# A change to a kernel

A Trainium2 kernel in Tile. Each change is traced through the code before it is run; then its result is given, and at the end why.

## The inputs

From the reference program:

~~~python
kernel_name = 'mk_gnn_preln_d1_gnn_r8_0cdbfd'
_drawn_inputs = setup_inputs
def setup_inputs(seed: int=0):
    np.random.seed(seed)
    _w = jnp.asarray
    def _rec_inputs():
        import jax
        import jax.numpy as jnp
        _gk = jax.random.key(seed)
        x = -0.0008691 + 1 * jax.random.normal(jax.random.fold_in(_gk, 1), (6250, 128), jnp.float32)
        _s = jax.random.randint(jax.random.fold_in(_gk, 2), (100000,), 0, 6250, jnp.int32)
        _d = jax.random.randint(jax.random.fold_in(_gk, 3), (100000,), 0, 6250, jnp.int32)
        _loop = jnp.arange(6250, dtype=jnp.int32)
        src = jnp.concatenate([_s, _d, _loop])
        dst = jnp.concatenate([_d, _s, _loop])
        _o = jnp.argsort(dst, stable=True)
        src = src[_o]
        dst = dst[_o]
        return (x, src, dst)
    x, src, dst = _rec_inputs()
    def _L0_gnn_setup():
        import jax, jax.numpy as jnp
        import numpy as np
        N_NODES = 1250
        N_EDGES = 80000
        IN_CH = 128
        OUT_CH = 128
        key = jax.random.key(seed)
        k1, k2, k3, k4 = jax.random.split(key, 4)
        x = jax.random.normal(k1, (N_NODES, IN_CH), dtype=jnp.float32)
        edge_index = jax.random.randint(k2, (2, N_EDGES), 0, N_NODES, dtype=jnp.int64)
        bound = 1.0 / np.sqrt(2 * IN_CH)
        W = jax.random.uniform(k3, (OUT_CH, 2 * IN_CH), dtype=jnp.float32, minval=-bound, maxval=bound)
        b = jax.random.uniform(k4, (OUT_CH,), dtype=jnp.float32, minval=-bound, maxval=bound)
        return {'x': x, 'W': W, 'b': b, 'edge_index': edge_index}
    _L0_gnn_all = _L0_gnn_setup()
    _L0_gnn_in = {k: v for k, v in _L0_gnn_all.items() if k in ('W', 'b')}
    del _L0_gnn_all
    return {'x': x, 'src': src, 'dst': dst, 'L0_gnn_W': _L0_gnn_in['W'], 'L0_gnn_b': _L0_gnn_in['b']}
def setup_inputs(seed=0):
    import zlib
    import numpy as np
    out = dict(_drawn_inputs(seed))
    spreads = {}
    factors = {}
    for name, (base, spread) in spreads.items():
        noise = np.random.default_rng([zlib.crc32(name.encode()), seed]).standard_normal(out[name].shape)
        drawn = base * np.exp(spread * noise) if base else spread * noise
        out[name] = jnp.asarray(drawn.astype(out[name].dtype))
    for name, factor in factors.items():
        out[name] = (out[name] * factor).astype(out[name].dtype)
    return out
~~~

## The kernel

This version passes the check below. Parts that the changes do not touch are left out, as marked.

~~~python
import math
from contextlib import ExitStack
import concourse.bass as bass
import concourse.tile as tile
from concourse import mybir
from concourse.masks import make_identity
F32 = mybir.dt.float32
F32R = mybir.dt.float32r
BF16 = mybir.dt.bfloat16
F16 = mybir.dt.float16
I32 = mybir.dt.int32
I16 = mybir.dt.int16
AF = mybir.ActivationFunctionType
ALU = mybir.AluOpType
PSUM = bass.MemoryType.PSUM
DRAM = bass.MemoryType.DRAM
P = 128
FMAX = float.fromhex("0x1.fffffep+127")
FMAXR = float.fromhex("0x1.ffep+127")
VMAX = 1.0e30
WMAX = 1.0e30
EPS = 1e-5
MAGIC = 12582912.0
L = 125
LD = 49
WIN = 1792
NBLK = WIN // P
REST = 512
PT = 411
NS = 432
POS = 44
U = 8
GB = 5
TL = 10
PL = TL // 2
SLOTS = 4
MID = 62
ONE = 50
SQ = 64
WN = 14
def divisor_near(n, target, most):
    return min((d for d in range(1, most + 1) if n % d == 0), key=lambda d: abs(d - target))
def gnn_kernel(tc, x, src, dst, W, b, out):
    nc = tc.nc
    N, C = x.shape
    E = src.shape[0]
    Q = N // L
    assert C == P and Q * L == N and Q <= ONE and P * LD >= N and E >= WIN
    SB = divisor_near(E, max(math.isqrt(E), 1 + E // 400), 2048)
    NB = E // SB
    assert NB <= 512
    NG = NS // U
    assert NS % U == 0
    GQ = 10
    LASTD = N - (P - 1) * LD
    PARTS = ((0, 112), (112, L))
    deg = E / N
    near = [min(max(round((P * i + P / 2) / deg - WN / 2), 0), LD - WN) for i in range(NBLK)]
    XD = LD - 3 * P * NBLK * 2 // (4 * C)
    V = nc.vector
    G_ = nc.gpsimd
    A_ = nc.scalar
    T_ = nc.tensor
    def at(ap, offset, pattern):
        return bass.AP(tensor=ap.tensor, offset=ap.offset + offset, ap=pattern)
    def gather(o, table, idx):
        G_.indirect_dma_start(out=o, out_offset=None, in_=table,
                              in_offset=bass.IndirectOffsetOnAxis(ap=idx, axis=0))
    with ExitStack() as ctx:
        const = ctx.enter_context(tc.tile_pool(name="const", bufs=1))
        dram = ctx.enter_context(tc.tile_pool(name="dram", bufs=1, space=DRAM))
        Bt = dram.tile([N + 1, C], F32, name="Bt")
        XA = dram.tile([N, C], F32, name="XA")
        ZC = 257
        NZ = -(-(PT * (P - 1) + NS) // (P * ZC))
        ODD = NZ * P * ZC
        assert ODD >= P * REST
        Lt = dram.tile([2 * ODD, 1], F32, name="Lt")
        Sz = dram.tile([2 * Q - 1, P], F16, name="Sz")
        Sm = dram.tile([2 * Q - 1, P], F16, name="Sm")
        So = dram.tile([2, P], F16, name="So")
        M = dram.tile([P * (NS + 1), C], F32, name="M")
        M_v = M.rearrange("(k p) c -> p k c", p=P)
        bad = const.tile([1, 1], I32, name="bad")
        ident = const.tile([P, P], F32, name="ident")
        wT = const.tile([P, 2 * C], F32, name="wT")
        bb = const.tile([L, C], F32, name="bb")
        eps = const.tile([L, 1], F32, name="eps")
        with ExitStack() as body:
            body.enter_context(tc.manual_schedule())
            keep = body.enter_context(tc.tile_pool(name="keep", bufs=1))
            identb = keep.tile([P, P], BF16, name="identb")
            nid = keep.tile([P, P], F32R, name="nid")
            Bp = keep.tile([L + 1, 2, Q, C], F32R, name="Bp")
            Sel = keep.tile([P, Q, P], F16, name="Sel")
            acc = keep.tile([P, Q * (L + 1)], F32, name="acc")
            IQ = keep.tile([P, Q, NBLK], BF16, name="IQ")
            IW = keep.tile([P, WN, NBLK], BF16, name="IW")
            IL = keep.tile([P, LD, NBLK], BF16, name="IL")
            T3 = keep.tile([P, 3, P, NBLK], BF16, name="T3")
            TQ, TD, TV = (T3[:, i] for i in range(3))
            Vb = [keep.tile([P, 512], F16, name=f"Vb{i}") for i in range(2)]
            Vsq = keep.tile([P, 512], F32, name="Vsq")
            zero = keep.tile([P, 2 * ZC], BF16, name="zero")
            rows = keep.tile([P, GB, U, C], F32, name="rows")
# ... lines 106 to 110 left out
            HX = keep.tile([P, Q * C], F32, name="HX")
            hx16 = HX.bitcast(BF16)
            lists = keep.tile([P, WIN // 2 + REST], F32, name="lists")
            ridx, slim = lists[:, :NS].bitcast(I32), lists[:, NS:2 * NS]
            sdl = lists[:, WIN // 2:]
            badc = keep.tile([P, 24], F32, name="badc")
            ones = keep.tile([P, P], F32, name="ones")
            nbias = keep.tile([P, LD + 1], F32, name="nbias")
            ends = keep.tile([P, LD + 1], F32, name="ends")
            has = keep.tile([P, LD], F32, name="has")
            part = keep.tile([P, LD], F32, name="part")
            S0 = keep.tile([P, 1], F32, name="S0")
            last_e = keep.tile([P, LD], I32, name="last_e")
            lane = keep.tile([P, 1], F32, name="lane")
            shift_c = keep.tile([P, 3], F32, name="shift_c")
# ... lines 126 to 129 left out
            SLOT = (P + 2 * WN) * NBLK
            NLP = P // 2
            def build(u):
                o = (u % SLOTS) * SLOT
                OHQ = hx16[:, o:o + P * NBLK].rearrange("p (q b) -> p q b", b=NBLK)
# ... lines 135 to 138 left out
                OHD = hx16[:, o:o + 2 * w * NBLK].rearrange("p (l w b) -> p l w b", w=w, b=NBLK)
                hots[u] = [OHQ, OHD]
                iw = IW if w == WN else IL
                def over(T, n):
                    return T[:, 2 * u:2 * u + 2].rearrange("p l (o b) -> p l o b", o=1).to_broadcast([P, 2, n, NBLK])
                def cmp_q(a, z):
                    iq = IQ[:, a:z].rearrange("p (o q) b -> p o q b", o=1).to_broadcast([P, 2, z - a, NBLK])
                    oh = at(OHQ, a * NBLK, [list(OHQ.ap[0]), [SQ * NBLK, 2], [NBLK, z - a], [1, NBLK]])
                    V.tensor_tensor(oh, over(TQ, z - a), iq, ALU.is_equal)
                def cmp_d():
                    i = iw.rearrange("p (o w) b -> p o w b", o=1).to_broadcast([P, 2, w, NBLK])
                    V.tensor_tensor(OHD, over(TD, w), i, ALU.is_equal)
                def mul_d():
                    V.tensor_tensor(OHD, OHD, over(TV, w), ALU.mult)
                return [cmp_d, mul_d, lambda: cmp_q(0, 25), lambda: cmp_q(25, Q)]
            def mats(u, b0, b1, ps_v):
                t, lp = divmod(u, PL)
                n = cols[t]
                if lp == 0 and b0 == 0:
                    pvs[t] = ps_v[0].tile([P, 512], F32, name=ps_v[1])
                    T_.matmul(pvs[t][:, :n], zero[:, :P], zero[:, :n], start=True, stop=True)
                OHQ, OHD = hots[u]
# ... lines 161 to 166 left out
            def values(t, a, z):
                z = min(z, cols[t] // (2 * LD))
                pv, v, f = (m[:, :cols[t]].rearrange("q (p l d) -> q l p d", l=2, d=LD) for m in (pvs[t], Vb[t % 2], Vsq))
                for l in range(2):
                    r = slice(SQ * l, SQ * l + Q)
                    A_.activation(f[SQ:SQ + Q, l, a:z], pv[r, l, a:z], AF.Square, bias=shift_c[r, 1:2])
                    A_.activation(v[:Q, l, a:z], pv[r, l, a:z], AF.Identity, bias=shift_c[r, 0:1])
                w = slice(a * 2 * LD, z * 2 * LD)
                A_.activation(Vb[t % 2][SQ:SQ + Q, w], Vsq[SQ:SQ + Q, w], AF.Identity, bias=shift_c[SQ:SQ + Q, 2:3])
            Gt = [None] * NG
            state = {"gathered": 0, "ran": 0, "prev": None}
            def gather_group():
                i = state["gathered"]
                state["gathered"] = i + 1
                G = rows[:, i % GB]
                Gt[i] = G
                for j in range(U):
                    k = i * U + j
                    gather(G[:, j], Bt[:, :], ridx[:, k:k + 1])
            def stream_step():
# ... lines 187 to 191 left out
                G = Gt[i]
# ... lines 193 to 198 left out
            def more_rows(to):
                while True:
                    if state["gathered"] < NG and state["ran"] > (state["gathered"] - GB) * U + U:
                        gather_group()
                        continue
                    if state["ran"] < min(to, NS, state["gathered"] * U):
                        stream_step()
                        continue
                    break
            with ExitStack() as pre:
                pool = pre.enter_context(tc.tile_pool(name="pre", bufs=1))
                ps_d = pre.enter_context(tc.tile_pool(name="ps_d", bufs=1, space=PSUM))
                ps_t = pre.enter_context(tc.tile_pool(name="ps_t", bufs=2, space=PSUM))
                ps_m = pre.enter_context(tc.tile_pool(name="ps_m", bufs=2, space=PSUM))
                dup_ = ps_d.tile([P, 4, 512], F32, name="dup").rearrange("p b n -> p (b n)")
                dup, spare = dup_[:, :WIN], dup_[:, WIN:]
                lasts_i = pool.tile([1, NB], I32, name="lasts_i")
                with nc.allow_non_contiguous_dma(reason="one element of each block"):
                    A_.dma_start(lasts_i, at(dst, SB - 1, [[E, 1], [SB, NB]]))
                w_sb = pool.tile([P, 2 * C], F32, name="w_sb")
                nc.sync.dma_start(w_sb, W)
                nc.sync.dma_start(bb, at(b, 0, [[0, L], [1, C]]))
                bsrc = pool.tile([33, C], F32, name="bsrc")
# ... lines 222 to 226 left out
                xs = HX[:L].rearrange("l (q c) -> l q c", c=C)
                def load_x(q0):
                    for p0, p1 in PARTS:
                        nc.sync.dma_start(xs[p0:p1, q0:q0 + GQ], x_l[p0:p1, q0:q0 + GQ])
                def after(e, a, q0):
                    e.tensor_copy(xs[:1, q0, :1], a[:1, :1])
                    if a.shape[0] == P:
                        e.tensor_copy(xs[96:L, q0, :1], a[96:L, :1])
                    load_x(q0)
# ... lines 236 to 241 left out
                thr = pool.tile([P, 1], F32, name="thr")
                KA = pool.tile([P, 64 + WIN], I16, name="KA")
                KB = pool.tile([P, 64 + WIN], I16, name="KB")
                negr = pool.tile([1, C], F32, name="negr")
                odd_i = pool.tile([P, 1], I32, name="odd_i")
                odd = pool.tile([P, 1], F32, name="odd")
                tri = pool.tile([P, P], F32, name="tri")
                rows_ = pool.tile([1, 4, P], F16, name="rows")
                crow = pool.tile([1, 2, P], F32, name="crow")
                shifts = pool.tile([P, 3], F32, name="shifts")
                onesb = pool.tile([P, 1], BF16, name="onesb")
                kk = sdl
                G_.iota(thr, pattern=[[1, 1]], base=0, channel_multiplier=LD, allow_small_or_imprecise_dtypes=True)
                G_.memset(ones, 1.0)
                make_identity(nc, ident)
                G_.memset(eps, EPS)
                G_.memset(zero, 0.0)
                G_.memset(negr, -FMAXR)
                G_.iota(odd_i, pattern=[[1, 1]], base=0, channel_multiplier=1)
                G_.iota(crow[:, 0], pattern=[[1, P]], base=-MID, channel_multiplier=0, allow_small_or_imprecise_dtypes=True)
                G_.iota(rows_[:, 0], pattern=[[2, P]], base=1 - 2 * MID, channel_multiplier=0,
                        allow_small_or_imprecise_dtypes=True)
                G_.memset(rows_[:, 1], -1.0)
                for i, v in enumerate((-0.5 * LD - 0.5, -0.25 * (LD * LD - 1), float(-L))):
                    G_.memset(shifts[:, i:i + 1], v)
                G_.iota(lane, pattern=[[1, 1]], base=0, channel_multiplier=1, allow_small_or_imprecise_dtypes=True)
                for i, v in enumerate((float(L - MID), L - MID + 0.5, -0.25)):
                    G_.memset(shift_c[:, i:i + 1], v)
                G_.memset(onesb, 1.0)
                G_.iota(IQ, pattern=[[1, Q], [0, NBLK]], base=0, channel_multiplier=0, allow_small_or_imprecise_dtypes=True)
                G_.iota(IL, pattern=[[1, LD], [0, NBLK]], base=1, channel_multiplier=0, allow_small_or_imprecise_dtypes=True)
                V.memset(badc, 0.0)
                V.memset(KA[:, :64], -1.0)
                V.memset(KB[:, :64], -1.0)
                V.tensor_copy(identb, ident)
                V.tensor_tensor(crow[:, 0], crow[:, 0], crow[:, 0], ALU.mult)
                V.tensor_scalar(crow[:, 0], crow[:, 0], -1.0, 1.0, op0=ALU.mult, op1=ALU.add)
                V.tensor_scalar(crow[:, 1], crow[:, 0], -2047.0, -2048.0, op0=ALU.is_lt, op1=ALU.mult)
                V.tensor_tensor(rows_[:, 3], crow[:, 0], crow[:, 1], ALU.subtract)
                V.tensor_copy(rows_[:, 2], crow[:, 1])
                nidb = pool.tile([P, P], BF16, name="nidb")
                V.tensor_scalar_mul(nid, ident, -1.0)
                V.tensor_scalar_mul(nidb, ident, -1024.0)
                V.tensor_scalar(odd_i, odd_i, 1, None, op0=ALU.bitwise_and)
                V.tensor_scalar(odd, odd_i, float(ODD), None, op0=ALU.mult)
                lasts_f = eqs[1][:1].bitcast(F32)[:, :NB]
                A_.copy(lasts_f, lasts_i)
                p = ps_m.tile([P, 512], F32, name="pm")
                T_.matmul(p[:, :NB], ones[:1, :], lasts_f, start=True, stop=True)
                junk = eqs[0]
                below = pool.tile([P, 1], F32, name="below")
                below_i = pool.tile([P, 1], I32, name="below_i")
                within = pool.tile([P, 1], F32, name="within")
                begin = pool.tile([P, 1], F32, name="begin")
                begin_i = pool.tile([P, 1], I32, name="begin_i")
                V.tensor_scalar(junk[:, :NB], p[:, :NB], thr, None, op0=ALU.is_lt, op1=ALU.add, accum_out=below)
                V.tensor_scalar_min(below, below, float(NB - 1))
                V.tensor_copy(below_i, below)
                blk = swin[:, :SB]
                gather(blk, dst.rearrange("(b s) -> b s", s=SB), below_i[:, 0:1])
                big = pool.tile([P, WIN], F32, name="big")
                blk_f = big[:, :SB]
                stats = pool.tile([L, Q, 6], F32, name="stats")
                mv = pool.tile([L, Q, 2], F32, name="mv")
                rstd = pool.tile([L, Q], F32, name="rstd")
                nmr = pool.tile([L, Q], F32, name="nmr")
                def moments(q0, q1):
                    for q in range(q0, q1):
                        V.bn_stats(stats[:, q], xs[:, q])
                    for q in range(q0, q1):
                        V.bn_aggr(mv[:, q], stats[:, q])
                def roots(q0, q1):
                    A_.activation(rstd[:, q0:q1], mv[:, q0:q1, 1], AF.Sqrt, bias=eps)
                def scales(q0, q1):
                    r = rstd[:, q0:q1]
                    V.reciprocal(r, r)
                    V.scalar_tensor_tensor(nmr[:, q0:q1], mv[:, q0:q1, 0], -1.0, r, op0=ALU.mult, op1=ALU.mult)
                w12 = pool.tile([P, C], F32, name="w12")
                bsel = pool.tile([P, L], F32R, name="bsel")
                brow = pool.tile([P, 2 * C], F32R, name="brow")
                whi = pool.tile([P, 2 * C], F32R, name="whi")
                wlo = pool.tile([P, 2 * C], F32R, name="wlo")
                V.tensor_sub(w12, w_sb[:, :C], w_sb[:, C:])
                p = ps_m.tile([P, 512], F32, name="pm")
                T_.transpose(p[:, :C], w_sb[:, C:], ident)
                T_.transpose(p[:, C:2 * C], w12, ident)
                A_.copy(whi, p[:, :2 * C])
                A_.copy(wT, p[:, :2 * C])
                V.memset(bsel.bitcast(F32), 0.0)
                V.memset(brow.bitcast(F32), 0.0)
                for r in (0, 32):
                    V.memset(bsel[r:r + 1].bitcast(F32), 1.0)
                    A_.copy(brow[r:r + 1, C:], bsrc[r:r + 1])
                V.tensor_tensor(wlo, wT, whi.bitcast(F32), ALU.subtract)
                V.tensor_tensor(brow[32:33, C:], bsrc[32:33], brow[32:33, C:].bitcast(F32), ALU.subtract)
                moments(0, GQ)
                roots(0, GQ)
                V.tensor_copy(blk_f, blk)
                after(V, blk_f[:1], GQ)
                V.tensor_scalar(junk[:, :SB], blk_f, thr, None, op0=ALU.is_lt, op1=ALU.add, accum_out=within)
                V.scalar_tensor_tensor(begin, below, float(SB), within, op0=ALU.mult, op1=ALU.add)
                V.tensor_scalar_min(begin, begin, float(E - WIN))
                V.tensor_copy(begin_i, begin)
                dwin = pool.tile([P, WIN], I32, name="dwin")
                gather(swin, src.rearrange("(e o) -> e o", o=1), begin_i[:, 0:1])
                gather(dwin, dst.rearrange("(e o) -> e o", o=1), begin_i[:, 0:1])
                scales(0, GQ)
                nthr = pool.tile([P, 1], F32, name="nthr")
                V.tensor_scalar(nthr, thr, -1.0, 1.0, op0=ALU.mult, op1=ALU.add)
                for i in range(NBLK):
                    G_.iota(IW[:, :, i], pattern=[[1, WN]], base=near[i] + 1, channel_multiplier=0,
                            allow_small_or_imprecise_dtypes=True)
                G_.iota(nbias, pattern=[[-2, LD + 1]], base=-1, channel_multiplier=0,
                        allow_small_or_imprecise_dtypes=True)
                G_.memset(none, -FMAX)
                G_.affine_select(out=tri, in_=ones, compare_op=ALU.is_gt, fill=0.0, base=0, pattern=[[1, P]],
                                 channel_multiplier=-1)
                G_.iota(kk, pattern=[[1, REST]], base=1, channel_multiplier=0, allow_small_or_imprecise_dtypes=True)
                moments(GQ, 2 * GQ)
                roots(GQ, 2 * GQ)
                scales(GQ, 2 * GQ)
                for q0 in range(2 * GQ, Q, GQ):
                    after(G_, dwin, q0)
                zf = zero.bitcast(F32)
                for o in (0, ODD):
                    for i in range(NZ):
                        nc.sync.dma_start(at(Lt, o + i * P * ZC, [[ZC, P], [1, ZC]]), zf)
                nc.sync.dma_start(Bt[:1], zf[:1, :C])
                for e, v, o in ((nc.sync, negr, 0), (nc.sync, zf[:1, :C], 1)):
                    e.dma_start(Bp[L:L + 1, o].bitcast(F32), at(v, 0, [list(v.ap[0]), [0, Q], [1, C]]))
                for T, i in ((Sz, 0), (Sm, 1)):
                    for q0 in (0, Q):
                        nc.sync.dma_start(T[q0:q0 + Q - 1], zero[:Q - 1, :P].bitcast(F16))
                    nc.sync.dma_start(T[Q - 1:Q], rows_[:, i])
                nc.sync.dma_start(at(So, 0, [[2 * P, 1], [1, 2 * P]]), rows_[:, 2:4])
                for T, k0 in ((Sz, 0), (Sm, SQ)):
                    nc.sync.dma_start(selv[k0:k0 + Q], at(T, 0, [[P, Q], [1, Q * P]]))
                    nc.sync.dma_start(selv[k0 + Q:k0 + SQ], at(Sz, 0, [[0, SQ - Q], [0, Q], [1, P]]))
                nc.sync.dma_start(selv[ONE:ONE + 2], at(So, 0, [[P, 2], [0, Q], [1, P]]))
                nc.sync.dma_start(M_v[:, 0], none)
                NP_ = Q // 2
                steps = [dict() for _ in range(NP_)]
                lhl = [pool.tile([P, 2, 2 * C], F32R, name=f"lhl{i}") for i in range(2)]
                V.memset(lw[96:], 0.0)
                def bo_of(k):
                    g, i = divmod(2 * k, GQ)
                    a = bos[:L, (g % 2) * GQ * C:(g % 2 + 1) * GQ * C].rearrange("l (q c) -> l q c", c=C)
                    return a, a[:, i:i + 2], i
                def slot(i, k):
                    a = (lw, *lhl)[i][:, k % 2]
                    return a.rearrange("l (j c) -> l j c", c=C)
                def ln_scale(k):
                    for j in range(2):
                        q = 2 * k + j
                        A_.activation(slot(0, k)[:L, j], xs[:, q], AF.Relu, scale=rstd[:, q:q + 1], bias=nmr[:, q:q + 1])
                def ln_turn(k):
                    st = steps[k]
                    st["pt"] = ps_t.tile([P, 2, P], F32, name="pt")
                    for j in range(2):
                        T_.matmul(st["pt"][:, j, :L + 1], slot(0, k)[:L + 1, j], ident[:L + 1, :L + 1], start=j == 0,
                                  stop=True, is_transpose=True, skip_group_check=True)
                    A_.copy(slot(1, k)[:, :, :L + 1], st["pt"][:, :, :L + 1])
                def ln_low(k):
                    st = steps[k]
                    T_.matmul(st["pt"][:, :, :L + 1], nid, slot(1, k)[:, :, :L + 1], start=False, stop=True,
                              skip_group_check=True)
                    A_.copy(slot(2, k)[:, :, :L + 1], st["pt"][:, :, :L + 1])
                def ln_mul(k):
                    st = steps[k]
                    st["pm"] = ps_m.tile([P, 2, 2 * C], F32, name="pm")
                    for j in range(2):
                        o = st["pm"][:L, j]
                        hi, lo = (slot(i, k)[:, j, :L] for i in (1, 2))
                        for a, w in ((bsel, brow), (hi, whi), (hi, wlo), (lo, whi), (lo, wlo)):
                            T_.matmul(o, a, w, start=j == 0 and a is bsel, stop=True, skip_group_check=True)
                    T_.matmul(st["pm"][:L, :, C:], ident[:L, :L], xs[:, 2 * k:2 * k + 2], start=False, stop=True,
                              skip_group_check=True)
                    bo, b2, i = bo_of(k)
                    A_.copy(Bp[:L, 0, 2 * k:2 * k + 2], st["pm"][:L, :, :C])
                    A_.copy(b2, st["pm"][:L, :, :C])
                    A_.copy(xs[:, 2 * k:2 * k + 2], st["pm"][:L, :, C:])
                    if i + 2 == GQ:
                        q0 = 2 * k + 2 - GQ
                        for p0, p1 in PARTS:
                            nc.sync.dma_start(Bt_l[p0:p1, q0:q0 + GQ], bo[p0:p1])
                            nc.sync.dma_start(XA_l[p0:p1, q0:q0 + GQ], xs[p0:p1, q0:q0 + GQ])
                def ln_rest(k):
                    st = steps[k]
                    T_.matmul(st["pm"][:L, :, :C], nid[:L, :L], Bp[:L, 0, 2 * k:2 * k + 2], start=False, stop=True,
                              skip_group_check=True)
                    A_.copy(Bp[:L, 1, 2 * k:2 * k + 2], st["pm"][:L, :, :C])
                ln_steps = NP_ + 4
                state["ln"] = 0
                def ln_to(n):
                    while state["ln"] < min(n, ln_steps):
                        k = state["ln"]
                        state["ln"] = k + 1
                        for f, d in ((ln_rest, 4), (ln_mul, 3), (ln_low, 2), (ln_turn, 1), (ln_scale, 0)):
                            if 0 <= k - d < NP_:
                                f(k - d)
                dlf = dwin.bitcast(F32)
                dlc = pool.tile([P, WIN], BF16, name="dlc")
                selfm = KB[:, :WIN].bitcast(BF16)
                v16 = lists[:, :WIN // 2].bitcast(BF16)
                q16 = pool.tile([P, WIN], BF16, name="q16")
                out_ = TV.rearrange("p s b -> p (s b)")
                ln_to(4)
                V.tensor_scalar(big, swin, (1 - Q) * 0.5, 1.0 / Q, op0=ALU.add, op1=ALU.mult)
                A_.activation(dlf, dwin, AF.Identity, bias=nthr)
                V.tensor_scalar(v16, big, MAGIC, -MAGIC, op0=ALU.add, op1=ALU.add)
                V.scalar_tensor_tensor(q16, v16, float(-Q), swin, op0=ALU.mult, op1=ALU.add)
                V.tensor_scalar(dlc, dlf, 0.0, float(LD + 1), op0=ALU.max, op1=ALU.min)
                V.scalar_tensor_tensor(KA[:, 64:], dlc, 64.0, q16, op0=ALU.mult, op1=ALU.add)
                V.tensor_copy(KB[:, 64:], KA[:, 63:63 + WIN])
                ln_to(6)
                A_.activation(out_, dlc, AF.Square, bias=shifts[:, 0:1])
                A_.activation(out_, out_, AF.Relu, bias=shifts[:, 1:2])
                A_.activation(big, swin, AF.Identity, bias=1.0)
                worth = v16
                A_.activation(worth, v16, AF.Identity, bias=shifts[:, 2:3])
                def turned(s_, t):
                    for b0 in range(0, NBLK, 8):
                        g = min(8, NBLK - b0)
                        pt = ps_t.tile([P, 8, P], BF16, name="ptb", tag="pt")
                        for j in range(g):
                            T_.transpose(pt[:, j], s_[:, (b0 + j) * P:(b0 + j + 1) * P], identb)
                        A_.copy(t[:, :, b0:b0 + g], pt[:, :g].rearrange("p b l -> p l b"))
                def count(m, e, first=False, last=False):
                    for c0 in range(0, WIN, 512):
                        c1 = min(c0 + 512, WIN)
                        T_.matmul(dup[:, c0:c1], m, e[:, c0:c1], start=first, stop=last)
                for s in range(1, POS + 1):
                    e = eqs[s % 3]
                    if s in (12, 24):
                        turned(*((q16, TQ) if s == 12 else (dlc, TD)))
                    if s == POS:
                        V.memset(e[:, :POS], 0.0)
                        V.tensor_tensor(e[:, POS:], dlc[:, POS:], dlc[:, :WIN - POS], ALU.is_equal)
                    else:
                        i1 = KB[:, 65 - s:65 - s + WIN] if s % 2 else KA[:, 64 - s:64 - s + WIN]
                        V.tensor_tensor(e, KA[:, 64:], i1, ALU.is_equal)
                    count(identb, e, first=s == 1)
                    for g, s0 in ((2, 8), (3, 14), (4, 20)):
                        if s == s0:
                            moments(g * GQ, (g + 1) * GQ)
                            roots(g * GQ, (g + 1) * GQ)
                        if s == s0 + 2:
                            scales(g * GQ, (g + 1) * GQ)
                    ln_to(6 + 9 * s // POS)
                V.scalar_tensor_tensor(selfm, dlf, nthr, swin, op0=ALU.subtract, op1=ALU.is_equal)
                count(nidb, out_)
                count(nidb, selfm, last=True)
                V.scalar_tensor_tensor(pk, dlc, 8192.0, big, op0=ALU.mult, op1=ALU.add)
                ln_to(ln_steps - 4)
                res = KA[:, :WIN].bitcast(BF16)
                csum = big
                V.tensor_scalar(res, dup, 0.0, None, op0=ALU.is_gt)
                V.tensor_tensor_scan(csum, onesb.to_broadcast([P, WIN]), res, 0.0, op0=ALU.add, op1=ALU.subtract)
                V.scalar_tensor_tensor(sh_, csum, float(1 << 19), res, op0=ALU.mult, op1=ALU.mult)
                nres = pool.tile([P, 1], F32, name="nres")
                ncap = pool.tile([P, 1], F32, name="ncap")
                V.tensor_tensor(pk, pk, sh_, ALU.bitwise_or)
                V.tensor_scalar(nres, csum[:, WIN - 1:WIN], -1.0, float(WIN), op0=ALU.mult, op1=ALU.add)
                V.tensor_scalar_min(ncap, nres, float(REST))
                T_.matmul(spare[:, :1], tri, ncap, start=True, stop=True)
                ln_to(ln_steps)
                where_i = pool.tile([P, 1], I32, name="where_i")
                for i in range(11):
# ... lines 510 to 513 left out
                    if s == 512:
                        parts = ((0, REST), (1024, min(1024 + REST, WIN - s)))
                    elif s == 1024:
                        parts = ((0, REST),)
                    for a, z in parts:
                        V.tensor_scalar(sh_[:, a:z], pk[:, a + s:z + s], 1 << (19 + i), None, op0=ALU.bitwise_and)
                        V.copy_predicated(pk[:, a:z], sh_[:, a:z], pk[:, a + s:z + s])
                    if i == 8:
                        V.tensor_scalar_add(S0, spare[:, :1], 0.0)
                        V.tensor_tensor(where_i, S0, odd, ALU.add)
                lv, lf = big[:, :REST], big[:, REST:2 * REST]
                li, ld = sh_[:, :REST], sh_[:, REST:2 * REST]
                V.tensor_scalar(ld, pk[:, :REST], 13, 63, op0=ALU.logical_shift_right, op1=ALU.bitwise_and)
                V.tensor_tensor(lf[:, 1:], ld[:, 1:], ld[:, :REST - 1], ALU.not_equal)
                V.memset(lf[:, :1], 1.0)
                V.tensor_scalar(li, pk[:, :REST], 8191, None, op0=ALU.bitwise_and)
                V.scalar_tensor_tensor(lf, lf, 0.5, li, op0=ALU.subtract, op1=ALU.mult)
                V.scalar_tensor_tensor(lv, kk, nres, lf, op0=ALU.is_le, op1=ALU.mult)
                G_.indirect_dma_start(out=Lt[:, :], out_offset=bass.IndirectOffsetOnAxis(ap=where_i[:, 0:1], axis=0),
                                      in_=lv, in_offset=None)
                pl = [big[:, 2 * REST:2 * REST + NS], KA.bitcast(F32)[:, :NS]]
                for a, o in zip(pl, (0, ODD)):
                    nc.sync.dma_start(a, at(Lt, o, [[PT, P], [1, NS]]))
                val = q16
                V.scalar_tensor_tensor(val, dup, 0.0, worth, op0=ALU.is_equal, op1=ALU.mult)
                turned(val, TV)
                V.tensor_scalar(li.bitcast(F32), kk, nres, 63.0, op0=ALU.is_gt, op1=ALU.mult)
                V.tensor_tensor(sdl, ld, li.bitcast(F32), ALU.max)
                V.memset(acc[:, N:], 0.0)
                for v in Vb:
                    G_.memset(v[96:], 0.0)
                    G_.memset(v[32:64], 1.0)
                for i in range(SLOTS):
                    for o in (Q, SQ + Q):
                        V.memset(hx16[:, i * SLOT + o * NBLK:i * SLOT + (o + SQ - Q) * NBLK], 0.0)
                V.tensor_tensor(pl[0], pl[0], pl[1], ALU.add)
                V.tensor_scalar_mul(slim, pl[0], -2.0)
                V.scalar_tensor_tensor(ridx, slim, -1.0, slim, op0=ALU.mult, op1=ALU.max)
                V.tensor_scalar_mul(slim, slim, 1.0e34)
                for _ in range(GB):
# ... lines 554 to 576 left out
                def bounded(t, n_, m_, c):
                    for v, op, o in ((VMAX, ALU.is_lt, badc[:m_, c:c + 1]), (-VMAX, ALU.is_gt, badc[:m_, c + 1:c + 2])):
                        V.tensor_scalar(fin_[:m_, :n_], t, v, None, op0=op, op1=ALU.add, accum_out=o)
                        V.tensor_scalar(o, o, -1.0, float(n_), op0=ALU.mult, op1=ALU.add)
                nrow = pool.tile([1, P], F32, name="nrow")
                p = ps_m.tile([P, 512], F32, name="pm")
# ... lines 583 to 596 left out
                fl = pool.tile([P, 2 * NBLK], F32, name="fl")
# ... lines 598 to 612 left out
            with ExitStack() as main:
                fin1 = main.enter_context(tc.tile_pool(name="fin1", bufs=1))
                mid = ExitStack()
                mid2 = mid.enter_context(ExitStack())
                ohp = mid2.enter_context(tc.tile_pool(name="ohp", bufs=5))
                two = mid2.enter_context(tc.tile_pool(name="two", bufs=2))
                ps_z = mid2.enter_context(tc.tile_pool(name="ps_z", bufs=3, space=PSUM))
                ps_s = mid2.enter_context(tc.tile_pool(name="ps_s", bufs=2, space=PSUM))
                ps_v = mid2.enter_context(tc.tile_pool(name="ps_v", bufs=1, space=PSUM))
                plan = {}
                def at_pair(t, i, f):
                    plan.setdefault((t, i), []).append(f)
# ... lines 625 to 635 left out
                        def piece(u=u, j=j):
                            if j == 0:
                                plan[u] = build(u)
                            plan[u][j]()
                        at_pair(t, 5 * r + j, piece)
                pairs = [(t, i) for t in range(len(tiles)) for i in range(0, Q, 2)]
                def one_hots(t, i):
                    n = cols[t]
                    both = []
                    for j in range(2):
                        z = ps_z.tile([P, 512], F32, name="z")
                        oh = ohp.tile([L + 1, TL * LD], F32R, name="oh")
                        T_.matmul(z[:, :n], Sel[:, Q - 1 - i - j], Vb[t % 2][:, :n], start=True, stop=True)
                        A_.activation(oh[:, :n], z[:L + 1, :n], AF.Relu)
                        both.append(oh)
                    return both
                def self_edges(q0):
                    pt = ps_z.tile([P, 512], F32, name="z")[:, :2 * (L + 1)].rearrange("c (j l) -> c j l", l=L + 1)
                    for j in range(2):
                        for e in range(2):
                            T_.matmul(pt[:, j], Bp[:L, e, q0 + j], nid[:L, :L + 1], start=e == 0, stop=e == 1)
                    A_.activation(acc[:, :N].rearrange("c (l q) -> c l q", q=Q)[:, :, q0:q0 + 2],
                                  pt[:, :, :L].rearrange("c j l -> c l j"), AF.Copy, scale=-1.0)
                oh = one_hots(*pairs[0])
                acc2 = None
                dump = fin1.tile([P, REST], BF16, name="dump")
                two_ = fin1.tile([P, LD], F32, name="two_")
# ... lines 663 to 667 left out
                xa0 = fin1.tile([P, XD, C], F32, name="xa")
                xa1 = t3f[:, :(LD - XD) * C].rearrange("p (d c) -> p d c", c=C)
                def xa_of(d0, d1):
                    return xa0[:, d0:d1] if d1 <= XD else xa1[:, d0 - XD:d1 - XD]
                def load_xa(d0, d1):
                    for e, d2, d3, p0, p1 in ((nc.sync, d0, min(d1, LASTD), 0, 112), (A_, d0, min(d1, LASTD), 112, P),
                                              (nc.sync, max(d0, LASTD), d1, 0, 112), (A_, max(d0, LASTD), d1, 112, P - 1)):
                        if d2 < d3:
                            e.dma_start(xa_of(d2, d3)[p0:p1],
                                        at(XA, (p0 * LD + d2) * C, [[LD * C, p1 - p0], [1, (d3 - d2) * C]]))
                def steps_until(k):
                    return min(NS, NS * max(k + 1 - wait, 0) // (until - wait))
                for k, (t, i) in enumerate(pairs):
                    n = cols[t]
                    c0 = tiles[t][0] * LD
                    if i == 0:
                        acc2 = two.tile([P, 2, TL * LD], F32, name="acc2")
# ... lines 685 to 687 left out
                    ps = ps_s.tile([P, 2, 512], F32, name="ps")
# ... lines 689 to 739 left out
                fin = mid.enter_context(tc.tile_pool(name="fin", bufs=1))
                ps_f = mid.enter_context(tc.tile_pool(name="ps_f", bufs=4, space=PSUM))
                p = ps_f.tile([P, 4, P], F32, name="pf")
                T_.matmul(p[:1, 0, :24], ones[:, :1], badc, start=True, stop=True)
                bsum = fin.tile([1, 1], F32, name="bsum")
# ... lines 745 to 747 left out
                for R, (d0, d1) in zip(Rg, groups):
                    for j0 in range(d0, d1, 4):
                        j1 = min(j0 + 4, d1)
                        p = ps_f.tile([P, 4, P], F32, name="pf")
# ... lines 752 to 765 left out
        EB = divisor_near(E, P, P)
        beyond = nc.values_load(bad[0:1, 0:1], min_val=0, max_val=1 << 24)
        with tc.If(beyond > 0):
            with tc.tile_pool(name="any", bufs=1) as pool, tc.tile_pool(name="any2", bufs=2) as work, \
                    tc.tile_pool(name="ps_a", bufs=2, space=PSUM) as ps_a:
                BT = pool.tile([P, N], F32, name="BT")
                best = pool.tile([P, N], F32, name="best")
                V.memset(best, -FMAX)
                for n in range(Q):
                    t = work.tile([L, C], F32, name="t")
                    nc.sync.dma_start(t, Bt[1 + n * L:1 + (n + 1) * L, :])
                    p = ps_a.tile([P, P], F32, name="pa")
                    T_.transpose(p[:, :L], t, ident[:L, :L])
                    V.tensor_copy(BT[:, n * L:(n + 1) * L], p[:, :L])
                sd = pool.tile([1, 2, EB], I32, name="sd")
# ... lines 781 to 788 left out
                for n in range(Q):
                    R = work.tile([L, C], F32, name="R")
                    a = work.tile([L, C], F32, name="a")
                    xo = work.tile([L, C], F32, name="xo")
                    none = work.tile([L, C], F32, name="none")
                    mask = work.tile([L, C], I32, name="mask")
                    st = work.tile([L, 8], F32, name="st")
                    hT = work.tile([P, P], F32, name="hT")
# ... lines 797 to 802 left out
                    p = ps_a.tile([P, P], F32, name="pa")
                    T_.transpose(p[:, :L], a, ident[:L, :L])
                    A_.activation(hT[:, :L], p[:, :L], AF.Relu)
                    p = ps_a.tile([P, P], F32, name="pa")
                    T_.matmul(p[:L], hT[:, :L], wT[:, C:], start=True, stop=True)
                    V.tensor_tensor(a, p[:L], bb, ALU.add)
                    p = ps_a.tile([P, P], F32, name="pa")
# ... lines 810 to 816 left out
_INS = ["x", "src", "dst", "L0_gnn_W", "L0_gnn_b"]
def kernel(**inputs):
# ... lines 819 to 823 left out
    for name in _INS:
        a = np.ascontiguousarray(inputs[name])
        arrays[f"in_{name}"] = a
        args.append(nc.dram_tensor(f"in_{name}", a.shape, mybir.dt.from_np(a.dtype), kind="ExternalInput").ap())
    args.append(nc.dram_tensor("out_x", inputs["x"].shape, F32, kind="ExternalOutput").ap())
# ... lines 829 to 833 left out
~~~

## The check

Each version is built for the chip and then run in the instruction-level simulator with its race detector on. The run must end, and the outputs must be finite and agree with the reference within bounds. A version can fail by a data race, a semaphore race, a deadlock, NaN or inf, wrong values, a read of memory that it has not written, or a refusal by the build. The simulator fills memory that was never written with NaN and refuses most reads of bytes that still belong to an earlier tile. Tile gives a tile its slot at its first write; tiles of one tag take their slots in the order in which the code first writes them, while other ready work may be reordered; a deadlock over slots is found when the kernel is built. The race detector takes semaphore waits and drains, with what follows from them, as order. Queue order serves between TensorE's matmuls and transposes, except in the row-tile case below; on another engine it does not order a compute instruction's write after an earlier compute instruction's read, whatever the distance. It also counts as data races, when nothing orders them, two engines on one PSUM bank and 32-partition quadrant, reads included; two matmuls from different row tiles of one tiling mode into one bank and quadrant; and two Pool instructions in which different Q7 cores both read or both write the same 16 partitions, the cores being counted from each operand's start partition. A wait on an engine's compute instruction covers its earlier compute instructions. Most reads of SBUF or PSUM bytes last written under another tensor's name are refused, padding included.

## Change 1, to the kernel above

~~~diff
--- before.py
+++ after.py
@@ -274,11 +274,6 @@
                 V.memset(KA[:, :64], -1.0)
                 V.memset(KB[:, :64], -1.0)
                 V.tensor_copy(identb, ident)
-                V.tensor_tensor(crow[:, 0], crow[:, 0], crow[:, 0], ALU.mult)
-                V.tensor_scalar(crow[:, 0], crow[:, 0], -1.0, 1.0, op0=ALU.mult, op1=ALU.add)
-                V.tensor_scalar(crow[:, 1], crow[:, 0], -2047.0, -2048.0, op0=ALU.is_lt, op1=ALU.mult)
-                V.tensor_tensor(rows_[:, 3], crow[:, 0], crow[:, 1], ALU.subtract)
-                V.tensor_copy(rows_[:, 2], crow[:, 1])
                 nidb = pool.tile([P, P], BF16, name="nidb")
                 V.tensor_scalar_mul(nid, ident, -1.0)
                 V.tensor_scalar_mul(nidb, ident, -1024.0)
@@ -318,7 +313,7 @@
                     V.scalar_tensor_tensor(nmr[:, q0:q1], mv[:, q0:q1, 0], -1.0, r, op0=ALU.mult, op1=ALU.mult)
                 w12 = pool.tile([P, C], F32, name="w12")
                 bsel = pool.tile([P, L], F32R, name="bsel")
-                brow = pool.tile([P, 2 * C], F32R, name="brow")
+                brow = pool.tile([P, 2, C], F32R, name="brow")
                 whi = pool.tile([P, 2 * C], F32R, name="whi")
                 wlo = pool.tile([P, 2 * C], F32R, name="wlo")
                 V.tensor_sub(w12, w_sb[:, :C], w_sb[:, C:])
@@ -331,9 +326,10 @@
                 V.memset(brow.bitcast(F32), 0.0)
                 for r in (0, 32):
                     V.memset(bsel[r:r + 1].bitcast(F32), 1.0)
-                    A_.copy(brow[r:r + 1, C:], bsrc[r:r + 1])
+                    A_.copy(brow[r:r + 1], bsrc[r:r + 1].rearrange("r (o c) -> r o c", o=1).to_broadcast([1, 2, C]))
                 V.tensor_tensor(wlo, wT, whi.bitcast(F32), ALU.subtract)
-                V.tensor_tensor(brow[32:33, C:], bsrc[32:33], brow[32:33, C:].bitcast(F32), ALU.subtract)
+                V.tensor_tensor(brow[32:33], bsrc[32:33].rearrange("r (o c) -> r o c", o=1).to_broadcast([1, 2, C]),
+                                brow[32:33].bitcast(F32), ALU.subtract)
                 moments(0, GQ)
                 roots(0, GQ)
                 V.tensor_copy(blk_f, blk)
@@ -348,6 +344,12 @@
                 scales(0, GQ)
                 nthr = pool.tile([P, 1], F32, name="nthr")
                 V.tensor_scalar(nthr, thr, -1.0, 1.0, op0=ALU.mult, op1=ALU.add)
+                V.tensor_tensor(crow[:, 0], crow[:, 0], crow[:, 0], ALU.mult)
+                V.tensor_scalar(crow[:, 0], crow[:, 0], -1.0, 1.0, op0=ALU.mult, op1=ALU.add)
+                V.tensor_scalar(crow[:, 1], crow[:, 0], -2047.0, -2048.0, op0=ALU.is_lt, op1=ALU.mult)
+                V.tensor_tensor(rows_[:, 3], crow[:, 0], crow[:, 1], ALU.subtract)
+                V.tensor_copy(rows_[:, 2], crow[:, 1])
+                V.memset(lw[96:], 0.0)
                 for i in range(NBLK):
                     G_.iota(IW[:, :, i], pattern=[[1, WN]], base=near[i] + 1, channel_multiplier=0,
                             allow_small_or_imprecise_dtypes=True)
@@ -357,9 +359,6 @@
                 G_.affine_select(out=tri, in_=ones, compare_op=ALU.is_gt, fill=0.0, base=0, pattern=[[1, P]],
                                  channel_multiplier=-1)
                 G_.iota(kk, pattern=[[1, REST]], base=1, channel_multiplier=0, allow_small_or_imprecise_dtypes=True)
-                moments(GQ, 2 * GQ)
-                roots(GQ, 2 * GQ)
-                scales(GQ, 2 * GQ)
                 for q0 in range(2 * GQ, Q, GQ):
                     after(G_, dwin, q0)
                 zf = zero.bitcast(F32)
@@ -379,10 +378,12 @@
                     nc.sync.dma_start(selv[k0 + Q:k0 + SQ], at(Sz, 0, [[0, SQ - Q], [0, Q], [1, P]]))
                 nc.sync.dma_start(selv[ONE:ONE + 2], at(So, 0, [[P, 2], [0, Q], [1, P]]))
                 nc.sync.dma_start(M_v[:, 0], none)
+                for l0, l1 in ((0, N // P * P), (N // P * P, N)):
+                    o, i = (a[l0:l1].rearrange("(p r) c -> p (r c)", p=min(P, l1 - l0)) for a in (XA, x))
+                    nc.sync.dma_start(o, i)
                 NP_ = Q // 2
                 steps = [dict() for _ in range(NP_)]
                 lhl = [pool.tile([P, 2, 2 * C], F32R, name=f"lhl{i}") for i in range(2)]
-                V.memset(lw[96:], 0.0)
                 def bo_of(k):
                     g, i = divmod(2 * k, GQ)
                     a = bos[:L, (g % 2) * GQ * C:(g % 2 + 1) * GQ * C].rearrange("l (q c) -> l q c", c=C)
@@ -409,13 +410,11 @@
                 def ln_mul(k):
                     st = steps[k]
                     st["pm"] = ps_m.tile([P, 2, 2 * C], F32, name="pm")
+                    T_.matmul(st["pm"][:L, :, C:], bsel, brow, start=True, stop=True, skip_group_check=True)
                     for j in range(2):
-                        o = st["pm"][:L, j]
                         hi, lo = (slot(i, k)[:, j, :L] for i in (1, 2))
-                        for a, w in ((bsel, brow), (hi, whi), (hi, wlo), (lo, whi), (lo, wlo)):
-                            T_.matmul(o, a, w, start=j == 0 and a is bsel, stop=True, skip_group_check=True)
-                    T_.matmul(st["pm"][:L, :, C:], ident[:L, :L], xs[:, 2 * k:2 * k + 2], start=False, stop=True,
-                              skip_group_check=True)
+                        for a, w in ((hi, whi), (hi, wlo), (lo, whi), (lo, wlo)):
+                            T_.matmul(st["pm"][:L, j], a, w, start=False, stop=True, skip_group_check=True)
                     bo, b2, i = bo_of(k)
                     A_.copy(Bp[:L, 0, 2 * k:2 * k + 2], st["pm"][:L, :, :C])
                     A_.copy(b2, st["pm"][:L, :, :C])
@@ -424,7 +423,7 @@
                         q0 = 2 * k + 2 - GQ
                         for p0, p1 in PARTS:
                             nc.sync.dma_start(Bt_l[p0:p1, q0:q0 + GQ], bo[p0:p1])
-                            nc.sync.dma_start(XA_l[p0:p1, q0:q0 + GQ], xs[p0:p1, q0:q0 + GQ])
+                            G_.dma_start(XA_l[p0:p1, q0:q0 + GQ], xs[p0:p1, q0:q0 + GQ], accum_op=ALU.add)
                 def ln_rest(k):
                     st = steps[k]
                     T_.matmul(st["pm"][:L, :, :C], nid[:L, :L], Bp[:L, 0, 2 * k:2 * k + 2], start=False, stop=True,
@@ -450,13 +449,16 @@
                 A_.activation(dlf, dwin, AF.Identity, bias=nthr)
                 V.tensor_scalar(v16, big, MAGIC, -MAGIC, op0=ALU.add, op1=ALU.add)
                 V.scalar_tensor_tensor(q16, v16, float(-Q), swin, op0=ALU.mult, op1=ALU.add)
-                V.tensor_scalar(dlc, dlf, 0.0, float(LD + 1), op0=ALU.max, op1=ALU.min)
-                V.scalar_tensor_tensor(KA[:, 64:], dlc, 64.0, q16, op0=ALU.mult, op1=ALU.add)
+                V.tensor_scalar(dlc, dlf, 0.5, LD + 0.5, op0=ALU.max, op1=ALU.min)
+                V.scalar_tensor_tensor(KA[:, 64:], dlc, 128.0, q16, op0=ALU.mult, op1=ALU.add)
                 V.tensor_copy(KB[:, 64:], KA[:, 63:63 + WIN])
-                ln_to(6)
                 A_.activation(out_, dlc, AF.Square, bias=shifts[:, 0:1])
                 A_.activation(out_, out_, AF.Relu, bias=shifts[:, 1:2])
+                sl16 = sh_.bitcast(BF16)[:, :WIN]
+                A_.activation(sl16, swin, AF.Identity, bias=nthr)
                 A_.activation(big, swin, AF.Identity, bias=1.0)
+                pkf = acc[:, :WIN]
+                A_.mul(pkf, dlc, 8192.0)
                 worth = v16
                 A_.activation(worth, v16, AF.Identity, bias=shifts[:, 2:3])
                 def turned(s_, t):
@@ -481,21 +483,25 @@
                         i1 = KB[:, 65 - s:65 - s + WIN] if s % 2 else KA[:, 64 - s:64 - s + WIN]
                         V.tensor_tensor(e, KA[:, 64:], i1, ALU.is_equal)
                     count(identb, e, first=s == 1)
-                    for g, s0 in ((2, 8), (3, 14), (4, 20)):
+                    for g, s0 in ((1, 1), (2, 9), (3, 17), (4, 25)):
                         if s == s0:
                             moments(g * GQ, (g + 1) * GQ)
                             roots(g * GQ, (g + 1) * GQ)
                         if s == s0 + 2:
                             scales(g * GQ, (g + 1) * GQ)
-                    ln_to(6 + 9 * s // POS)
-                V.scalar_tensor_tensor(selfm, dlf, nthr, swin, op0=ALU.subtract, op1=ALU.is_equal)
+                    ln_to(4 + 14 * max(s - 3, 0) // (POS - 6))
+                V.tensor_tensor(selfm, dlc, sl16, ALU.is_equal)
                 count(nidb, out_)
                 count(nidb, selfm, last=True)
-                V.scalar_tensor_tensor(pk, dlc, 8192.0, big, op0=ALU.mult, op1=ALU.add)
+                G_.tensor_tensor(pk, pkf, big, ALU.add)
                 ln_to(ln_steps - 4)
                 res = KA[:, :WIN].bitcast(BF16)
                 csum = big
                 V.tensor_scalar(res, dup, 0.0, None, op0=ALU.is_gt)
+                first = out_
+                A_.activation(first, dup, AF.Square)
+                A_.activation(first, first, AF.Relu, scale=-1.0, bias=1.0)
+                move = dup.bitcast(I32)
                 V.tensor_tensor_scan(csum, onesb.to_broadcast([P, WIN]), res, 0.0, op0=ALU.add, op1=ALU.subtract)
                 V.scalar_tensor_tensor(sh_, csum, float(1 << 19), res, op0=ALU.mult, op1=ALU.mult)
                 nres = pool.tile([P, 1], F32, name="nres")
@@ -516,8 +522,8 @@
                     elif s == 1024:
                         parts = ((0, REST),)
                     for a, z in parts:
-                        V.tensor_scalar(sh_[:, a:z], pk[:, a + s:z + s], 1 << (19 + i), None, op0=ALU.bitwise_and)
-                        V.copy_predicated(pk[:, a:z], sh_[:, a:z], pk[:, a + s:z + s])
+                        V.tensor_scalar(move[:, a:z], pk[:, a + s:z + s], 1 << (19 + i), None, op0=ALU.bitwise_and)
+                        V.copy_predicated(pk[:, a:z], move[:, a:z], pk[:, a + s:z + s])
                     if i == 8:
                         V.tensor_scalar_add(S0, spare[:, :1], 0.0)
                         V.tensor_tensor(where_i, S0, odd, ALU.add)
@@ -535,7 +541,7 @@
                 for a, o in zip(pl, (0, ODD)):
                     nc.sync.dma_start(a, at(Lt, o, [[PT, P], [1, NS]]))
                 val = q16
-                V.scalar_tensor_tensor(val, dup, 0.0, worth, op0=ALU.is_equal, op1=ALU.mult)
+                V.tensor_tensor(val, first, worth, ALU.mult)
                 turned(val, TV)
                 V.tensor_scalar(li.bitcast(F32), kk, nres, 63.0, op0=ALU.is_gt, op1=ALU.mult)
                 V.tensor_tensor(sdl, ld, li.bitcast(F32), ALU.max)
~~~

### Trace

1. The hunks, in order.
   - The five V lines on `crow`/`rows_` move below `nthr`, and `V.memset(lw[96:], 0.0)` joins them.
   - `brow` becomes `[P, 2, C]`, with the bias in both halves.
   - `moments/roots/scales(GQ, 2*GQ)` move into the count loop as group 1.
   - Two DMAs copy `x` into `XA`. The `ident` matmul that added `xs` goes, and the `XA_l` store becomes an accumulating G_ DMA.
   - In `ln_mul`, one bias matmul covers both `C:` halves.
   - `dlc` is clamped to 0.5 and `LD + 0.5`, and the key multiplier becomes 128.
   - `sl16` (in `sh_`) and `pkf` (in `acc`) are new. `selfm` uses `sl16`, and `pk` is added on G_.
   - `first` is put in `out_`, and the mask `move` in `dup`.
   - `val` becomes `first * worth`.

2. Is `rows_` ready before its DMAs? The V lines that write `rows_[:, 2]` and `rows_[:, 3]` still precede `nc.sync.dma_start(at(So,...), rows_[:, 2:4])` and follow the iota into `crow[:, 0]`. `lw` is defined in an omitted line and its memset precedes `ln_scale`. This closes on the printed order.

3. Does the new PSUM group in `ln_mul` add up? The bias matmul writes `pm[:L, :, C:]`, that is 2 x 128 columns at stride 256, with `start=True`. The Trainium skill's PSUM page says this clears the written bits of the whole bank on the quadrants written.
   - The next matmul, `(hi, whi)` for j = 0, covers columns 0..255. It overwrites 0..127, whose bits are clear, and adds onto 128..255. For j = 1 columns 256..383 are overwritten and 384..511 added to.
   - `bsel` has ones in rows 0 and 32, so `brow[0] + brow[32]` gives the bias in high and low parts. Both are written by `A_.copy` and the V subtract after the memset.
   - 512 fp32 fill one bank. This closes.

4. Does `XA` get x exactly once? The rows split as 0..6143 (6250 // 128 * 128 = 6144) and 6144..6249 (106 rows, p = 106). Both are written before the accumulating DMAs in the code, through the same DRAM tile, so the RAW dependency is tracked. Accumulation issued from GpSimd is the legal side. `xs` then holds only `pm[..., C:]`, so x is not added twice. This closes.

5. Are the new keys distinct? `dlc` is 0.5, 1..49 or 49.5, all exact in bf16. `q16` lies between about -25 and 25. The key is `128*dlc + q`, at most 6336 + 25, within int16. The smallest gap between two `dlc` values is 64 in the key, wider than the spread of q. `KA[:, :64]` is -1, and the smallest key is 64 - 25 = 39. This closes.

6. Is `selfm` right? `sl16` is src + 1 - thr in bf16. Inside 1..49 it is exact, and larger integers do not round into that range. `dlc` of 0.5 or 49.5 never equals an integer. So `selfm` is 1 exactly for self edges inside the window. The bytes of `sl16` lie in `sh_`, written next by the `sh_` line after the scan. Where `sh_` and `pk` are placed is in omitted lines.

7. Does `out_` still mark edges outside the window? The lines are `A_.activation(out_, dlc, AF.Square, bias=shifts[:, 0:1])` and `A_.activation(out_, out_, AF.Relu, bias=shifts[:, 1:2])`. `out_` is `TV.rearrange(...)`, and `T3` is BF16. `shifts` holds -0.5*49 - 0.5 = -25 and -0.25*(2401 - 1) = -600; those lines are untouched.
   - Before: `dlc` = 50 gave 625, stored in bf16 (spacing 4 between 512 and 1024) as 624; 624 - 600 = 24, so marked.
   - After: `dlc` = 49.5 gives 24.5 squared = 600.25, stored as 600. Relu(600 - 600) = 0. `dlc` = 0.5 gives the same 600 and 0.
   - In-window 24 squared = 576 still gives 0.
   So `out_` is 0 everywhere, and `count(nidb, out_)` subtracts nothing.

8. Do unmarked outside edges do harm? In `val`, `TD` of 49.5 matches no integer of `IW` or `IL`, so the dense path is unharmed. The residual path remains. E = 206250 and deg = 33, so 49 nodes hold about 1617 of the 1792 window entries. About 175 trailing entries have `dlc` = 49.5.
   - At s = POS = 44, `V.tensor_tensor(e[:, POS:], dlc[:, POS:], dlc[:, :WIN - POS], ALU.is_equal)` yields 1 for each outside entry 44 or more places into its run, about 130 of them. Shorter distances with equal q add more.
   - With no -1024 their `dup` is above 0, and `res` becomes 1. They are counted in `nres`.

9. What do they carry? `pkf` is 49.5 * 8192 = 405504 = 49 * 8192 + 4096, and `pk` = 405504 + src + 1. It fits below 1 << 19, so the shift field is intact, but the 13-bit source field is not: `li = pk & 8191` gives (4096 + src + 1) mod 8192. For src + 1 from 2155 to 4095, `li` is 6251 to 8191.

10. Do such entries reach the gather? Real residuals come first: 33 edges over 50 q values collide about 8 to 9 times per node, near 420 per partition. NS = 432 and PT = 411 agree with that. The outside entries follow, up to REST = 512.
    - `lv` keeps entries with `kk <= nres`, so roughly 90 per partition pass. `ncap` packs them into `Lt`, which is read back contiguously over PT * 127 + NS entries.
    - `lf` is ±0.5 * li, `slim = -2 * pl[0]`, and `ridx` is its absolute value, li.
    - `gather(G[:, j], Bt[:, :], ridx[:, k:k + 1])` has no bound argument, and `Bt` has N + 1 = 6251 rows, 0..6250. About a third of the outside entries index past it.
    - Omitted lines 554 to 576 follow `ridx`, but its printed value is already past the table.

11. Could the fallback under `tc.If(beyond > 0)` hide this? The count of residuals may well set `bad`, whose lines are partly omitted. The `If` stands after the body, so the gathers of `Bt` have run by then.

12. Remaining places. `move = dup.bitcast(I32)` is a 4-byte VectorE write to PSUM, with one PSUM input to `copy_predicated`; legal. `first` reads `dup` on ScalarE before `move` overwrites it, a tracked WAR. `G_.tensor_tensor(pk, pkf, big)` has SBUF operands by its printed inputs. `pkf` lies in `acc[:, :1792]` and is read before `self_edges` writes there.

13. Weighing. The bf16 rounding of 600.25 to 600 holds on every schedule. It unmarks the window's outside edges, whose source field the 49.5 in `pkf` corrupts, and so drives the gather past the last row of `Bt`. Forecast: an out-of-bounds access comes first. If that access were tolerated, wrong values or the fallback would come next.

Verdict before the run: it reads memory that it has not written, or goes out of bounds (chance of passing: 5 in 100).

### Result

The version was refused by the build.

~~~text
AssertionError: tensor_tensor on nc.gpsimd: an integer add needs in0, in1 and out of one dtype, got dt.float32, dt.float32 and dt.int32 (neuron-cc: NCC_EBIR028 "Integer TensorTensor operation add requires matching dtypes for all operands"); convert first, or use nc.vector.tensor_tensor
  line 836, in kernel: gnn_kernel(tc, *args)
  line 496, in gnn_kernel: G_.tensor_tensor(pk, pkf, big, ALU.add)
~~~

## Trying a fix

The message refuses `G_.tensor_tensor(pk, pkf, big, ALU.add)`: two float32 inputs and an int32 output. The change split the old `V.scalar_tensor_tensor` into `A_.mul(pkf, dlc, 8192.0)` and this Pool add, whose integer form needs one dtype throughout. `pk` must stay int32 for the bitwise lines, so the add needs a converting engine: VectorE, which the message offers and which wrote `pk` before. No other `G_.tensor_tensor` is printed.

A second fault waits behind it. Steps 7 to 10 hold: 24.5 squared is stored in bf16 as 600, and the -600 shift leaves `out_` zero. The shift must lie between 576, the largest square inside, and 600. `-0.25 * (LD * LD - LD)` is -588: 0 inside the window, 12 outside.

~~~diff
--- before.py
+++ after.py
@@ -263,5 +263,5 @@
                         allow_small_or_imprecise_dtypes=True)
                 G_.memset(rows_[:, 1], -1.0)
-                for i, v in enumerate((-0.5 * LD - 0.5, -0.25 * (LD * LD - 1), float(-L))):
+                for i, v in enumerate((-0.5 * LD - 0.5, -0.25 * (LD * LD - LD), float(-L))):
                     G_.memset(shifts[:, i:i + 1], v)
                 G_.iota(lane, pattern=[[1, 1]], base=0, channel_multiplier=1, allow_small_or_imprecise_dtypes=True)
@@ -494,5 +494,5 @@
                 count(nidb, out_)
                 count(nidb, selfm, last=True)
-                G_.tensor_tensor(pk, pkf, big, ALU.add)
+                V.tensor_tensor(pk, pkf, big, ALU.add)
                 ln_to(ln_steps - 4)
                 res = KA[:, :WIN].bitcast(BF16)
~~~

VectorE converts the exact float sums, at most 411754, into int32. An outside edge now subtracts 12 * 1024 from `dup`, far more than its at most 44 matches, so it is neither a residual nor a first edge, and its half-valued `pk` field is never used. No space is added. The remaining risk is the left-out placement of `sh_`, `pk` and `lw`, and other uses of `acc`: an overlap with `sl16` or `pkf` could give wrong values. Chance of passing: 73 in 100.

The patched version passed the check.

The run confirms that the version builds and passes with both edits; no run tested either alone, and none was on a chip. The patch cures the fault but gives up the Pool add. "needs a converting engine" is too strong: the message also offers to convert first, and with int32 inputs the add could stay on Pool. "never used" is too: `ld` reads all `REST` slots, and `kk`, compared with `nres`, masks those past the count.

## Why change 1 failed

The rule that decides is the message's own: an integer add on `nc.gpsimd` takes operands of one dtype. The Trainium skill's page on the GPSIMD engine likewise ties the exact integer add to one 32-bit integer dtype on all three. Before the change the Vector engine did the multiply, the add and the conversion in one instruction, so the Pool rule did not apply.

On a chip. The build refuses this version, so no program exists and nothing reaches a chip.

The trace in hindsight. Step 12 stopped short: "`G_.tensor_tensor(pk, pkf, big)` has SBUF operands by its printed inputs." That sentence is true, but it checks memory only, not dtypes. `keep.tile([P, Q * (L + 1)], F32, name="acc")`, `pool.tile([P, WIN], F32, name="big")` and `V.tensor_tensor(pk, pk, sh_, ALU.bitwise_or)` showed fp32 inputs going to a field-packed integer.

The arithmetic of step 7 holds, and the patched version moves that threshold. The gather past `Bt` in steps 8 to 10 is likely but was never run: the build stopped the failing version first, and the patched version mends both places at once. Step 13 ranked that fault first without settling whether every added instruction builds.

Step 5 also has the range of `q16` wrong: `(1 - Q) * 0.5` shifts src by -24.5 before the rounding, so `q16` runs from 0 to 49, as `IQ` does, and the keys run from 64 to at most 6385. Its conclusion stands, because 49 is still below the gap of 64.

To carry over. When an elementwise add is put on GpSimd, check the dtype of both inputs and the output: an integer add there needs all three of one dtype, and here the int32 output alone made the add an integer one.
